# A change to a kernel

A Trainium2 kernel in Tile for eight cores. Each change is traced through the code before it is run; then its result is given, and at the end why.

## The inputs

From the reference program:

~~~python
kernel_name = 'mk_prb_d1_jaxref_r4_49d362'
~~~

The reference program's inputs, by name, type and shape, before any split over the cores:

~~~text
L0_attn_x: bfloat16 [4, 512, 512]
L0_attn_Win: bfloat16 [2048, 512]
L0_attn_Wconv: bfloat16 [1024, 1, 4]
L0_attn_bconv: bfloat16 [1024]
L0_attn_Wx: bfloat16 [160, 1024]
L0_attn_Wdt: bfloat16 [1024, 128]
L0_attn_bdt: bfloat16 [1024]
L0_attn_Wout: bfloat16 [512, 1024]
L0_attn_A_log: bfloat16 [1024, 16]
L0_attn_D: bfloat16 [1024]
L0_ffn_w_gating: bfloat16 [2, 512, 2048]
L0_ffn_w_linear: bfloat16 [2048, 512]
~~~

## The kernel

This version passes the check below.

~~~python
import concourse.bass as bass
import concourse.tile as tile
from concourse import mybir
from concourse.libnrt import PhysicalAddress, get_dma_mask_from_physical, logical_to_physical_core_id
from concourse.masks import make_identity
BF = mybir.dt.bfloat16
F16 = mybir.dt.float16
F32 = mybir.dt.float32
I16 = mybir.dt.int16
AF = mybir.ActivationFunctionType
ALU = mybir.AluOpType
POOL = mybir.EngineType.Pool
ORDERED = {mybir.EngineType.PE, mybir.EngineType.Activation, mybir.EngineType.DVE, POOL}
GROUPS = [list(range(8))]
L = 512
H = 512
NT = 4
ND = 4
N = 16
R = 128
NK = 8
TS = 384
EPS = 1e-5
S8 = 2.0 ** -8
RC = 1.5 * 2.0 ** 30
XC = 512 + 128
def input_shard_spec():
    b = ("core_a", "core_b")
    return {
        "L0_attn_x": (b, None, None),
        "L0_attn_Wconv": ("hbm", None, None),
        "L0_attn_bconv": ("hbm",),
        "L0_attn_Wx": (None, "hbm"),
        "L0_attn_Wdt": ("hbm", None),
        "L0_attn_bdt": ("hbm",),
        "L0_attn_Wout": (None, "hbm"),
        "L0_attn_A_log": ("hbm", None),
        "L0_attn_D": ("hbm",),
        "L0_ffn_w_gating": (None, None, "hbm"),
        "L0_ffn_w_linear": ("hbm", None),
    }
def _send(arm, cc, dst, src, peer_rank, sem):
    lg = arm.logical
    pp = logical_to_physical_core_id(lg - lg % 8 + peer_rank, arm.node_id_4, trn_type="TRN2")
    pa = PhysicalAddress.from_phys(pp)
    mask = get_dma_mask_from_physical(arm.pa.phys, pp)
    cc.remote_dma(dst, src, remote_sem=sem, pid=pa.pnc, routing_id=arm.pa.rid, dma_engine_mask=mask)
    return bin(mask).count("1")
def kernel(tc: tile.TileContext, ins: dict, outs: list) -> None:
    nc = tc.nc
    x_d, Win_d = ins["L0_attn_x"], ins["L0_attn_Win"]
    out_d = outs[0]
    half = nc.sync.partition_id() % 2
    with (
        tc.sbuf_pool(name="sb", bufs=1) as sb,
        tc.sbuf_pool(name="wk", bufs=2) as wk,
        tc.tile_pool(name="dr", bufs=1, space=bass.MemoryType.DRAM) as dr,
        tc.psum_pool(name="ps", bufs=2) as ps,
        tc.manual_schedule(engines=ORDERED),
    ):
        V, S, P, T = nc.vector, nc.scalar, nc.gpsimd, nc.tensor
        x = sb.tile([128, NT, H], BF, name="x")
        for h in range(2):
            nc.sync.dma_start(out=x[:, 2 * h:2 * h + 2], in_=x_d[0, 256 * h:256 * h + 256].rearrange("(t p) h -> p t h", p=128))
        win = sb.tile([128, 8, H], BF, name="win", tag="s1")
        nc.sync.dma_start(out=win[:, 0:4, :], in_=Win_d[bass.ds(half * 512, 512), :].rearrange("(t p) h -> p t h", p=128))
        wx = sb.tile([128, H], BF, name="wx")
        wx2 = sb.tile([32, H], BF, name="wx2")
        wcv = sb.tile([128, ND, 4], BF, name="wcv")
        smal = sb.tile([128, 3, ND], BF, name="smal")
        alog = sb.tile([128, ND, N], BF, name="alog")
        S.dma_start(out=wcv[:], in_=ins["L0_attn_Wconv"][:, :, :].rearrange("(t p) o k -> p t (o k)", p=128))
        for i, k in ((0, "L0_attn_bconv"), (1, "L0_attn_bdt"), (2, "L0_attn_D")):
            S.dma_start(out=smal[:, i, :], in_=ins[k][:].rearrange("(t p) -> p t", p=128))
        S.dma_start(out=wx[:], in_=ins["L0_attn_Wx"][0:128, :])
        S.dma_start(out=wx2[:], in_=ins["L0_attn_Wx"][128:160, :])
        S.dma_start(out=alog[:], in_=ins["L0_attn_A_log"][:, :].rearrange("(t p) n -> p t n", p=128))
        nc.sync.dma_start(out=win[:, 4:8, :], in_=Win_d[bass.ds(half * 512 + 1024, 512), :].rearrange("(t p) h -> p t h", p=128))
        wdt = sb.tile([128, ND, R], BF, name="wdt")
        nc.sync.dma_start(out=wdt[:], in_=ins["L0_attn_Wdt"][:, :].rearrange("(t p) r -> p t r", p=128))
        wg = sb.tile([128, 2, 4, 1024], BF, name="wg", tag="big")
        for g in range(2):
            nc.sync.dma_start(out=wg[:, g], in_=ins["L0_ffn_w_gating"][g].rearrange("(k p) f -> p k f", p=128))
        wl = sb.tile([128, NK, H], BF, name="wl")
        nc.sync.dma_start(out=wl[:], in_=ins["L0_ffn_w_linear"][:, :].rearrange("(k p) f -> p k f", p=128))
        wo = sb.tile([128, 4, H], BF, name="wo")
        nc.sync.dma_start(out=wo[:], in_=ins["L0_attn_Wout"][:, :].rearrange("(k p) f -> p k f", p=128))
        wz = sb.tile([128, 512], BF, name="wz", tag="s10")
        V.memset(wz[:], 0.0)
        idb = sb.tile([128, 128], BF, name="idb")
        make_identity(nc, idb[:])
        hsp = sb.tile([128, ND, L + 4], BF, name="hsp", tag="s5")
        P.memset(hsp[:, :, 0:4], 0.0)
        xp = sb.tile([128, XC], BF, name="xp")
        xr = sb.tile([128, XC], BF, name="xr")
        wcf = sb.tile([128, ND, 4], F32, name="wcf")
        sm = sb.tile([128, 3, ND], F32, name="sm")
        dgc = sb.tile([128, ND, 4, 128], BF, name="dgc", tag="s6")
        dgD = sb.tile([128, ND, 128], BF, name="dgD")
        NDA = 7
        dAs = [sb.tile([128, 2 * L], F32, name=f"dA{i}") for i in range(NDA)]
        for t_ in dAs:
            P.memset(t_[:, 0:L + 1:L], 0.0)
        warm = sb.tile([128, 1], F32, name="warm")
        P.memset(warm[:], 1.0)
        aneg = sb.tile([128, ND, N], F32, name="aneg")
        S.activation(warm[:], warm[:], AF.Sqrt)
        P.tensor_copy(wcf[:], wcv[:])
        P.tensor_copy(sm[:], smal[:])
        for d in (0, 2, 3):
            for k in range(4):
                P.tensor_scalar(dgc[:, d, k, :], idb[:], wcf[:, d, k:k + 1], None, ALU.mult)
        idh = sb.tile([128, 128], F16, name="idh")
        P.tensor_copy(idh[:], idb[:])
        idx = sb.tile([128, 128], BF, name="idx")
        P.tensor_scalar(idx[:], idb[:], 2.0 ** -17, None, ALU.mult)
        for d in range(ND):
            P.tensor_scalar(dgD[:, d, :], idb[:], sm[:, 2, d:d + 1], None, ALU.mult)
        def pst(tag, dt=F32, cols=L):
            return ps.tile([128, cols], dt, name=tag, tag=tag)
        def warmup(n):
            p = pst("mm")
            for _ in range(n):
                T.matmul(p[:], wz[:, 0:128], wz[:], start=True, stop=True)
        def transp(dst, srcs, ident, dt, eng, tag):
            p = pst(tag, dt)
            w = 0
            for s in srcs:
                rows = s.shape[0]
                T.transpose(p[:, w:w + rows], s, ident[:rows, :rows])
                w += rows
            src = p[:, :w]
            if len(dst.shape) == 3:
                src = src.rearrange("p (k t) -> p k t", k=dst.shape[1])
            if eng == "v":
                V.tensor_copy(dst, src)
            else:
                S.copy(dst, src)
        def qround(ap):
            v = ap.bitcast(I16)
            V.tensor_scalar(v, v, RC, RC, ALU.add, ALU.subtract)
        winT = sb.tile([128, 4, 1024], BF, name="winT")
        xnT = sb.tile([128, 4, L], BF, name="xnT", tag="s8")
        xqT = sb.tile([128, 4, L], F16, name="xqT", tag="s11")
        st = sb.tile([128, NT, 6], F32, name="st")
        mv = sb.tile([128, NT, 2], F32, name="mv")
        rs = sb.tile([128, NT], F32, name="rs")
        rs8 = sb.tile([128, NT], F32, name="rs8")
        xn = sb.tile([128, NT, H], BF, name="xn", tag="s3")
        xq = sb.tile([128, NT, H], F16, name="xq", tag="s4")
        wxT = sb.tile([128, ND, 160], BF, name="wxT")
        wdtT = sb.tile([128, 512], BF, name="wdtT")
        for h in (0, 1):
            hh = slice(2 * h, 2 * h + 2)
            for t in (2 * h, 2 * h + 1):
                V.bn_stats(st[:, t, :], x[:, t, :])
                V.bn_aggr(mv[:, t, :], st[:, t, :])
            V.tensor_scalar(rs[:, hh], mv[:, hh, 1], EPS, None, ALU.add)
            S.activation(rs[:, hh], rs[:, hh], AF.Sqrt)
        for t in range(NT):
            if t % 2 == 0:
                V.reciprocal(rs[:, t:t + 2], rs[:, t:t + 2])
            V.tensor_scalar(xn[:, t, :], x[:, t, :], mv[:, t, 0:1], rs[:, t:t + 1], ALU.subtract, ALU.mult)
        warmup(13)
        pwx = pst("mm", BF, 4 * 160)
        for d in range(ND):
            T.transpose(pwx[:, d * 160:d * 160 + 128], wx[:, d * 128:(d + 1) * 128], idb[:])
            T.transpose(pwx[:, d * 160 + 128:(d + 1) * 160], wx2[:, d * 128:(d + 1) * 128], idb[0:32, 0:32])
        S.copy(wxT[:].rearrange("p d c -> p (d c)"), pwx[:])
        pwi = ps.tile([128, 4, L], BF, name="db", tag="db")
        for k in range(4):
            for e in range(4):
                T.transpose(pwi[:, k, e * 128:(e + 1) * 128], win[:, e, k * 128:(k + 1) * 128], idb[:])
        for k in (0, 2):
            S.copy(winT[:, k:k + 2, 0:512], pwi[:, k:k + 2, :])
        pxn = ps.tile([128, 4, L], BF, name="db", tag="db")
        for t in range(NT):
            for k in range(4):
                T.transpose(pxn[:, k, t * 128:(t + 1) * 128], xn[:, t, k * 128:(k + 1) * 128], idb[:])
        warmup(4)
        for k in (0, 2):
            V.tensor_copy(xnT[:, k:k + 2, :], pxn[:, k:k + 2, :])
        S.activation(aneg[:], alog[:], AF.Exp)
        S.activation(warm[:], warm[:], AF.Silu)
        u = sb.tile([128, ND, L], BF, name="u")
        def hs(d, eng):
            p = pst("mm")
            for k in range(4):
                T.matmul(p[:], winT[:, k, d * 128:(d + 1) * 128], xnT[:, k, :], start=(k == 0), stop=(k == 3))
            if eng == "s":
                S.copy(hsp[:, d, 4:], p[:])
            else:
                V.tensor_copy(hsp[:, d, 4:], p[:])
        def conv(d):
            p = pst("y")
            for k in range(4):
                T.matmul(p[:], dgc[:, d, k, :], hsp[:, d, 1 + k:1 + k + L], start=(k == 0), stop=(k == 3))
            return p
        cva = sb.tile([128, L], F32, name="cva", tag="s7")
        def conv_ew(d, eng):
            a = cva[:]
            eng.tensor_scalar(a, hsp[:, d, 1:1 + L], wcf[:, d, 0:1], None, ALU.mult)
            for k in range(1, 4):
                eng.scalar_tensor_tensor(a, hsp[:, d, 1 + k:1 + k + L], wcf[:, d, k:k + 1], a, ALU.mult, ALU.add)
            return a
        def silu(d, p):
            S.activation(u[:, d, :], p, AF.Silu, bias=sm[:, 0, d:d + 1])
        wgq = wg[:].bitcast(F16)
        wlq = wl[:].bitcast(F16)
        def quant(eng, q, w):
            eng.tensor_scalar(q, w, S8, None, ALU.mult)
            v = w.bitcast(I16)
            eng.tensor_scalar(v, v, RC, RC, ALU.add, ALU.subtract)
        hs(1, "v")
        c1 = conv_ew(1, V)
        quant(V, wgq[:, 0], wg[:, 0])
        hs(0, "s")
        hs(2, "s")
        c0 = conv(0)
        silu(0, c0[:])
        hs(3, "s")
        c2 = conv(2)
        silu(2, c2[:])
        transp(wdtT[:], [wdt[:, d, :] for d in range(ND)], idb, BF, "v", "mm")
        c3 = conv(3)
        silu(1, c1)
        silu(3, c3[:])
        for k in range(2):
            transp(winT[:, k, 512:1024], [win[:, 4 + e, k * 128:(k + 1) * 128] for e in range(4)], idb, BF, "v", "mm")
        V.tensor_scalar(aneg[:], aneg[:], -1.0, None, ALU.mult)
        pa = ps.tile([128, 2, L], F32, name="db", tag="db")
        order = (0, 2, 1, 3)
        for d in order:
            T.matmul(pa[:, 0, :], wxT[:, d, 0:128], u[:, d, :], start=(d == 0), stop=(d == 3))
        for t in range(NT):
            for d in order:
                T.matmul(pa[:, 1, t * 32:(t + 1) * 32], u[:, d, t * 128:(t + 1) * 128], wxT[:, d, 128:160], start=(d == 0), stop=(d == 3))
        V.tensor_copy(xp[:, 0:512], pa[:, 0, :])
        V.tensor_copy(xp[:, 512:640], pa[:, 1, 0:128])
        for k in (2, 3):
            transp(winT[:, k, 512:1024], [win[:, 4 + e, k * 128:(k + 1) * 128] for e in range(4)], idb, BF, "s", "mm")
        V.tensor_scalar(rs8[:], rs[:], S8, None, ALU.mult)
        for t in range(NT):
            V.tensor_scalar(xq[:, t, :], x[:, t, :], mv[:, t, 0:1], rs8[:, t:t + 1], ALU.subtract, ALU.mult)
        qround(xq[:])
        with tc.collective(replica_groups=GROUPS, shared_outs=[xr[:]], sems=1, alternate_barrier_sems=True) as cc:
            for arm in tc.SwitchCoreId([POOL]):
                _send(arm, cc, xr[:], xp[:], (arm.logical % 8) ^ 1, cc.sems[0])
            cc.wait_inc(cc.sems[0], 16, acquire=[xr[:]], expected_ns=2000)
        sg = sb.tile([128, ND, L], BF, name="sg")
        def f_sg(d, act=False):
            p = pst("mm" if act else "y")
            for k in range(4):
                T.matmul(p[:], winT[:, k, 512 + d * 128:512 + (d + 1) * 128], xnT[:, k, :], start=(k == 0), stop=(k == 3))
            if act:
                S.activation(sg[:, d, :], p[:], AF.Silu)
            else:
                S.copy(sg[:, d, :], p[:])
        f_sg(0, True)
        f_sg(1, True)
        S.activation(warm[:], warm[:], AF.Softplus)
        dtin = sb.tile([128, L], BF, name="dtin", tag="s10")
        V.tensor_add(dtin[:], xp[:, 0:512], xr[:, 0:512])
        bt = sb.tile([128, NT, N], F32, name="bt")
        ctm = sb.tile([128, NT, N], BF, name="ctm")
        bc0 = xp[:, 512:640].rearrange("p (t n) -> p t n", t=NT)
        bc1 = xr[:, 512:640].rearrange("p (t n) -> p t n", t=NT)
        V.tensor_add(bt[:], bc0[:, :, 0:16], bc1[:, :, 0:16])
        V.tensor_add(ctm[:], bc0[:, :, 16:32], bc1[:, :, 16:32])
        ct = sb.tile([16, L], BF, name="ct")
        cdr = dr.tile([16, L], BF, name="cdr")
        cb = sb.tile([128, N, L], BF, name="cb")
        dg = sb.tile([128, NT, N, 128], BF, name="dg")
        for a, b in ((2, 4), (4, 8), (8, 16)):
            for t in range(NT):
                P.affine_select(dg[:, t, a:b, :], bt[:, t, a:b].unsqueeze(2).to_broadcast([128, b - a, 128]), [[0, b - a], [1, 128]],
                                ALU.is_equal, 0.0, base=0, channel_multiplier=-1)
        dt = sb.tile([128, ND, L], F32, name="dt", tag="s1")
        du = sb.tile([128, ND, L], BF, name="du")
        duT = sb.tile([128, NT, ND, 128], BF, name="duT")
        def dt_mm(d, tag):
            p = pst(tag)
            T.matmul(p[:], wdtT[:, d * 128:(d + 1) * 128], dtin[:], start=True, stop=True)
            return p
        def dt_act(d, p):
            S.activation(dt[:, d, :], p[:], AF.Softplus, bias=sm[:, 1, d:d + 1])
        def diag_b(n):
            for t in range(NT):
                V.tensor_scalar(dg[:, t, n, :], idb[:], bt[:, t, n:n + 1], None, ALU.mult)
        dt_act(0, dt_mm(0, "mm"))
        diag_b(0)
        diag_b(1)
        V.tensor_mul(du[:, 0, :], dt[:, 0, :], u[:, 0, :])
        pct = pst("mm", BF)
        for t in range(NT):
            T.transpose(pct[0:16, t * 128:(t + 1) * 128], ctm[:, t, :], idb[:])
        V.tensor_copy(ct[:], pct[0:16, :])
        nc.sync.dma_start(out=cdr[:], in_=ct[:])
        for n0 in range(0, N, 4):
            nc.sync.dma_start(out=cb[:, n0:n0 + 4, :], in_=cdr[n0:n0 + 4, :].unsqueeze(0).to_broadcast([128, 4, L]))
        gu = sb.tile([128, NK, L], F16, name="gu")
        up = sb.tile([128, NK, L], F16, name="up")
        woT = sb.tile([128, ND, H], BF, name="woT", tag="s6")
        ffo = sb.tile([128, NT, H], BF, name="ffo", tag="s4")
        yg = sb.tile([128, ND, L], BF, name="yg", tag="s5")
        part1 = sb.tile([128, 3 * H], BF, name="part1", tag="s3")
        part2 = sb.tile([128, H], BF, name="part2")
        zero = sb.tile([128, 8], F32, name="zero")
        P.memset(zero[:], 0.0)
        hl = sb.tile([128, 2, N], BF, name="hl")
        def f_in(g, j):
            p = pst("mm")
            for k in range(4):
                T.matmul(p[:], wgq[:, g, k, j * 128:(j + 1) * 128], xqT[:, k, :], start=(k == 0), stop=(k == 3))
            S.mul((gu, up)[g][:, j, :], p[:], 256.0)
        def f_xq(t):
            transp(xqT[:, :, t * 128:(t + 1) * 128], [xq[:, t, k * 128:(k + 1) * 128] for k in range(4)], idh, F16, "v", "mm")
        def f_gelu():
            S.activation(sg[:, 2:4], sg[:, 2:4], AF.Silu)
            for a in (0, 4):
                S.activation(gu[:, a:a + 4, :], gu[:, a:a + 4, :], AF.Gelu_apprx_tanh, scale=256.0)
        def f_act(a):
            V.tensor_mul(up[:, a:a + 4, :], up[:, a:a + 4, :], gu[:, a:a + 4, :])
            qround(up[:, a:a + 4, :])
        fd = {}
        def f_down(t, q):
            if q == 0:
                fd[t] = pst("mm")
                T.matmul(fd[t][:], idx[:], x[:, t, :], start=True, stop=False)
            for j in range(4 * q, 4 * q + 4):
                T.matmul(fd[t][:], up[:, j, t * 128:(t + 1) * 128], wlq[:, j, :], start=False, stop=(j == NK - 1))
            if q == 1:
                S.mul(ffo[:, t, :], fd[t][:], 65536.0)
        def f_wo(d):
            transp(woT[:, d, :], [wo[:, k, d * 128:(d + 1) * 128] for k in range(4)], idb, BF, "s", "mm")
        def g_du(d):
            P.tensor_mul(du[:, d, :], dt[:, d, :], u[:, d, :])
        def g_duT(d, eng="s"):
            transp(duT[:, :, d, :], [du[:, d, t * 128:(t + 1) * 128] for t in range(NT)], idb, BF, eng, "mm")
        items, groups = [], []
        for d in range(ND):
            for n0 in range(0, N, 2):
                items.append((d, list(range(n0, n0 + 2)), 0, L if d < 2 else TS, 0))
                if n0 % 4 == 0:
                    groups.append((d, list(range(n0, n0 + 4)), [len(items) - 1, len(items)]))
        for d in (2, 3):
            for ns in (range(0, 6), range(6, 11), range(11, 16)):
                items.append((d, list(ns), TS, L, 1))
                groups.append((d, list(ns), [len(items) - 1]))
        NI = len(items)
        gof = {i: g for g, (_, _, its) in enumerate(groups) for i in its}
        dbp, hhs, hcs, py, zeroed = {}, {}, {}, {}, {}
        def shape(i):
            d, ns, t0, t1, c = items[i]
            return d, ns, t0, t1, c, t1 - t0 + c
        def g_db(i):
            d, ns, t0, t1, c, w = shape(i)
            p = ps.tile([128, 1024], F32, name="db", tag="db")
            dbp[i] = p
            for j, n in enumerate(ns):
                for t in range(t0 // 128, t1 // 128):
                    a = j * w + c + t * 128 - t0
                    cuts = [a, 512, a + 128] if a < 512 < a + 128 else [a, a + 128]
                    for b, e in zip(cuts, cuts[1:]):
                        T.matmul(p[:, b:e], duT[:, t, d, :], dg[:, t, n, b - a:e - a], start=True, stop=True)
            if c:
                lo = sum(1 for j in range(len(ns)) if j * w < 512)
                for a, b in ((0, lo), (lo, len(ns))):
                    T.matmul(p[:, a * w:(b - 1) * w + 1:w], idb[:], hl[:, d - 2, ns[a]:ns[a] + b - a], start=True, stop=True)
        def g_exp(i):
            d, ns, t0, t1, c, w = shape(i)
            da = dAs[i % NDA]
            if zeroed.get(i % NDA, L) != w:
                S.copy(da[:, w:(len(ns) - 1) * w + 1:w], zero[:, 0:len(ns) - 1])
                zeroed[i % NDA] = w
            for j, n in enumerate(ns):
                S.activation(da[:, j * w + 1:(j + 1) * w], dt[:, d, t0 + 1 - c:t1], AF.Exp, scale=aneg[:, d, n:n + 1])
        def g_scan(i):
            d, ns, t0, t1, c, w = shape(i)
            g = gof[i]
            if i == groups[g][2][0]:
                hhs[g] = wk.tile([128, 2048], BF, name="hh", bufs=3)
            k = (i - groups[g][2][0]) * 2 * w
            m = len(ns) * w
            V.tensor_tensor_scan(hhs[g][:, k:k + m], dAs[i % NDA][:, 0:m], dbp[i][:, 0:m], 0.0, ALU.mult, ALU.add)
        def g_hc(g, eng):
            d, ns, its = groups[g]
            _, _, t0, t1, c, w = shape(its[0])
            m = len(ns)
            hv = hhs[g][:, 0:m * w].rearrange("p (n l) -> p n l", n=m)
            hcs[g] = wk.tile([128, 2048], BF, name="hc", bufs=3)
            if t1 == TS:
                eng.tensor_copy(hl[:, d - 2, ns[0]:ns[0] + m], hv[:, :, TS - 1])
            eng.tensor_mul(hcs[g][:, 0:m * (t1 - t0)].rearrange("p (n l) -> p n l", n=m), hv[:, :, c:], cb[:, ns[0]:ns[0] + m, t0:t1])
        def g_y(g):
            d, ns, its = groups[g]
            _, _, t0, t1, c, w = shape(its[0])
            l = t1 - t0
            if ns[0] == 0:
                py[d, t0] = pst("y")
                T.matmul(py[d, t0][:, 0:l], dgD[:, d, :], u[:, d, t0:t1], start=True, stop=False)
            for j, n in enumerate(ns):
                T.matmul(py[d, t0][:, 0:l], idb[:], hcs[g][:, j * l:(j + 1) * l], start=False, stop=(n == N - 1))
        def g_yg(d, t0, t1):
            V.tensor_mul(yg[:, d, t0:t1], py[d, t0][:, 0:t1 - t0], sg[:, d, t0:t1])
        po = {}
        def o_acc(t, d):
            if d is None:
                po[t] = pst("mm")
                T.matmul(po[t][:], idb[:], ffo[:, t, :], start=True, stop=False)
            else:
                T.matmul(po[t][:], yg[:, d, t * 128:(t + 1) * 128], woT[:, d, :], start=False, stop=(d == ND - 1))
        def o_out(t, eng):
            dst = part1[:, t * H:(t + 1) * H] if t < 3 else part2[:]
            (S.copy if eng is S else eng.tensor_copy)(dst, po[t][:])
        prt1 = sb.tile([128, 3 * H], BF, name="prt1", tag="s11")
        prt2 = sb.tile([128, H], BF, name="prt2", tag="s10")
        ev1 = sb.tile([128, 4 * 3 * H], BF, name="ev1", tag="big")
        ev2 = sb.tile([128, 4 * H], BF, name="ev2", tag="s8")
        def fill():
            xfill = x_d[0].rearrange("(p t) h -> p (t h)", p=128)
            for k in range(3):
                nc.sync.dma_start(out=ev1[:, k * 2048:(k + 1) * 2048], in_=xfill)
            nc.sync.dma_start(out=ev2[:], in_=xfill)
            nc.sync.dma_start(out=prt1[:], in_=xfill[:, 0:1536])
            nc.sync.dma_start(out=prt2[:], in_=xfill[:, 0:512])
        def links(arm, ranks):
            return sum(bin(get_dma_mask_from_physical(
                logical_to_physical_core_id(arm.logical - arm.logical % 8 + r, arm.node_id_4, trn_type="TRN2"), arm.pa.phys)).count("1") for r in ranks)
        units = {}
        def put(i, f, *a):
            units.setdefault(i, []).append((f, a))
        for d in range(1, ND):
            put(8 * d - 5, g_duT, d)
        put(12, g_yg, 0, 0, L)
        put(20, g_yg, 1, 0, L)
        put(28, g_yg, 2, 0, TS)
        put(3, V.tensor_scalar, wgq[:, 1], wg[:, 1], S8, None, ALU.mult)
        put(5, qround, wg[:, 1])
        put(8, V.tensor_scalar, wlq, wl[:], S8, None, ALU.mult)
        put(10, qround, wl[:])
        order = [(f_in, 0, j) for j in range(NK)] + [(f_in, 1, j) for j in range(NK)]
        for (f, *a), k in zip(order, (1, 2, 4, 5, 5, 6, 7, 8, 8, 9, 10, 10, 11, 12, 12, 13)):
            put(k, f, *a)
        put(13, f_gelu)
        put(18, f_act, 0)
        put(20, f_act, 4)
        for d, k in enumerate((21, 23, 25, 27)):
            put(k, f_wo, d)
        for k, (t, q) in zip((19, 21, 21, 22, 23, 24, 25, 26), ((0, 0), (0, 1), (1, 0), (1, 1), (2, 0), (2, 1), (3, 0), (3, 1))):
            put(k, f_down, t, q)
        for d in (None, 0, 1):
            put(28, o_acc, 0, d)
        put(29, o_acc, 0, 2)
        for d in (None, 0, 1, 2):
            put(29, o_acc, 1, d)
        LOOK = 6
        g_exp(0)
        f_sg(2)
        f_sg(3)
        g_duT(0, "v")
        f_xq(0)
        f_xq(1)
        g_db(0)
        f_xq(2)
        f_xq(3)
        g_db(1)
        pdt = {d: dt_mm(d, "y" if d < 3 else "mm") for d in (1, 2, 3)}
        for i in range(1, LOOK):
            g_exp(i)
        for d in (1, 2, 3):
            dt_act(d, pdt[d])
        def step(i):
            g_scan(i)
            g = gof[i]
            if i == groups[g][2][-1]:
                if g in (0, 3, 6):
                    g_du(g // 3 + 1)
                g_hc(g, V if g == 15 or g >= 18 else P)
            if i + 2 < NI:
                g_db(i + 2)
            for g in range(14):
                if groups[g][2][-1] + 3 == i:
                    g_y(g)
            if i + LOOK < NI:
                g_exp(i + LOOK)
            for f, a in units.get(i, ()):
                f(*a)
        for i in range(32):
            step(i)
        g_y(14)
        g_y(15)
        step(32)
        g_yg(3, 0, TS)
        for t in range(3):
            if t == 2:
                for d in (None, 0, 1, 2):
                    o_acc(t, d)
            o_acc(t, 3)
            o_out(t, S)
        fill()
        step(33)
        g_y(16)
        with tc.collective(replica_groups=GROUPS, shared_outs=[prt1[:], prt2[:], ev1[:], ev2[:]], sems=4, alternate_barrier_sems=True) as cc:
            def pair(prt, part, sem):
                for arm in tc.SwitchCoreId([POOL]):
                    me = arm.logical % 8
                    if me % 2:
                        _send(arm, cc, prt[:], part[:], me ^ 1, sem)
                    else:
                        if me == 0 and part is part1:
                            cc.wait_entry_barrier(synchronizes=[])
                        cc.wait_inc(sem, links(arm, [me ^ 1]), acquire=[prt[:]], expected_ns=2000)
            def gather(ev, width, sem):
                for arm in tc.SwitchCoreId([POOL]):
                    me = arm.logical % 8
                    if me == 0:
                        cc.wait_inc(sem, links(arm, [2, 4, 6]), acquire=[ev[:]])
                    elif me % 2 == 0:
                        _send(arm, cc, ev[:, me // 2 * width:(me // 2 + 1) * width], ev[:, 0:width], 0, sem)
            pair(prt1, part1, cc.sems[0])
            step(34)
            g_y(17)
            step(35)
            for d in (None, 0, 1):
                o_acc(3, d)
            g_y(18)
            V.tensor_add(ev1[:, 0:1536], prt1[:], part1[:])
            gather(ev1, 1536, cc.sems[1])
            for t in range(3):
                nc.sync.dma_start(out=out_d[:, t * 128:(t + 1) * 128, :].rearrange("b p h -> p b h"),
                                  in_=ev1[:].rearrange("p (b t h) -> p t b h", b=4, t=3)[:, t])
            step(36)
            g_yg(2, TS, L)
            g_y(19)
            step(37)
            g_y(20)
            o_acc(3, 2)
            g_y(21)
            g_yg(3, TS, L)
            o_acc(3, 3)
            o_out(3, V)
            pair(prt2, part2, cc.sems[2])
            V.tensor_add(ev2[:, 0:512], prt2[:], part2[:])
            gather(ev2, 512, cc.sems[3])
        nc.scalar.dma_start(out=out_d[:, TS:L, :].rearrange("b p h -> p b h"), in_=ev2[:].rearrange("p (b h) -> p b h", b=4))
~~~

## The check

Each version is built for the chip and then run in the instruction-level simulator with its race detector on. The run must end, and the outputs must be finite and agree with the reference within bounds. A version can fail by a data race, a semaphore race, a deadlock, NaN or inf, wrong values, a read of memory that it has not written, or a refusal by the build. The simulator fills memory that was never written with NaN and refuses most reads of bytes that still belong to an earlier tile. Tile gives a tile its slot at its first write; tiles of one tag take their slots in the order in which the code first writes them, while other ready work may be reordered; a deadlock over slots is found when the kernel is built.

## Change 1, to the kernel above

~~~diff
--- before.py
+++ after.py
@@ -445,10 +445,16 @@
         put(13, f_gelu)
         put(18, f_act, 0)
         put(20, f_act, 4)
-        for d, k in enumerate((21, 23, 25, 27)):
+        for d, k in enumerate((20, 22, 24, 27)):
             put(k, f_wo, d)
-        for k, (t, q) in zip((19, 21, 21, 22, 23, 24, 25, 26), ((0, 0), (0, 1), (1, 0), (1, 1), (2, 0), (2, 1), (3, 0), (3, 1))):
+        for k, (t, q) in zip((19, 21, 22, 23, 25, 26, 33, 34), ((0, 0), (0, 1), (1, 0), (1, 1), (2, 0), (2, 1), (3, 0), (3, 1))):
             put(k, f_down, t, q)
+        def keep_warm(n):
+            p = pst("mm")
+            for _ in range(n):
+                T.matmul(p[:], idb[:], winT[:, 0, 0:512], start=True, stop=True)
+        for k in range(14, 19):
+            put(k, keep_warm, 3)
         for d in (None, 0, 1):
             put(28, o_acc, 0, d)
         put(29, o_acc, 0, 2)
~~~

### Trace

1. The hunk, line by line.
- `f_wo` moves from steps 21, 23, 25, 27 to 20, 22, 24, 27. It touches PSUM tag "mm", `woT` (tag "s6"), `wo`, PE and ACT.
- `f_down` moves to 19, 21, 22, 23, 25, 26, 33, 34. It touches `fd[t]` (tag "mm"), `up`, `wlq`, `x`, `idx`, `ffo` (tag "s4"). The last two calls now fall after `fill()`, and the very last falls inside the second collective.
- New `keep_warm(3)` at steps 14 to 18: one "mm" tile each, reading `idb` and `winT[:, 0, 0:512]`.

2. `f_wo` inputs and output. `wo` is loaded by DMA at the top. `woT` shares "s6" with `dgc`, whose last reads are the `conv` matmuls before the step loop. First write is now step 20. First consumers: `put(28, o_acc, 0, d)` for d=0,1, step 29 for d=2, and `o_acc(t, 3)` after step 32 for d=3. The writers at 20, 22, 24, 27 all precede these in code, so the tracked read-after-write edges have writers. Closed.

3. Does `f_down` still follow its operands? `put(18, f_act, 0)` makes `up[:, 0:4]` before `f_down(0,0)` at 19, which reads j=0..3. `put(20, f_act, 4)` makes `up[:, 4:8]` before `f_down(0,1)` at 21. `wlq` is scaled at step 8 and rounded at step 10. The zip has eight steps for eight pairs, every t gets q=0 before q=1, so `fd[t]` exists when q=1 uses it.

4. Could "mm" (two slots, one bank each) jam in steps 19 to 27?
- 19: `g_duT(3)` takes and copies out a tile, then fd[0] opens.
- 20: `f_wo(0)` uses the other slot, released by its `S.copy`.
- 21: fd[0] closes, with `S.mul(ffo[:, 0])`.
- 22: `f_wo(1)` first (its put was registered first), then fd[1] opens; 23 closes it.
- 24: `f_wo(2)`. 25 and 26: fd[2]. 27: `f_wo(3)`.
At most one group is held open while another tile passes, so two slots suffice. The open fd bank is not shared with the transposes, and by the Trainium skill's PSUM page `first_mm` clears bits only in its own 2 KiB bank, so the partial sum of fd[0] survives step 20.

5. Steps 28 to 34. At 28 `po[0]` opens, at 29 `po[1]`; both slots are then held through step 32. Does anything ask for "mm" in 30 to 32? The units lists hold none there. After step 32: `o_acc(0,3)`, `o_out(0,S)` frees one; `o_acc(1,3)`, `o_out(1,S)` frees the other; at t=2 `po[2]` opens and is copied out by `o_out(2,S)`. Then `fill()`, then step 33 opens fd[3]. Its slot's last reader is one of those `S.copy` calls, already earlier in ACT order and dependent only on earlier PE work. No cycle.

6. Is fd[3] broken between 33 and 34? Between the halves come `g_y(16)` (tag "y") and `g_db(35)`, `g_db(36)` (tag "db"): other banks. Step 34 finishes with j=4..7 and `S.mul(ffo[:, 3, :])`. `po[3]` opens only after step 35, in the other slot or after fd[3] is read, and `o_acc(3, None)` reads `ffo[:, 3, :]`, written earlier in code. No other step needed ffo[3] sooner: step 28 reads ffo[0], 29 reads ffo[1], the t=2 loop reads ffo[2].

7. Does `fill()` or a peer's write destroy what fd[3] reads? `ev1` is in "big" over `wg`, `ev2` in "s8" over `xnT`, `prt1` in "s11" over `xqT`, `prt2` in "s10" over `dtin`. fd[3] reads `idx`, `x`, `up`, `wl`: each has a tag of its own. The fill DMA reads DRAM `x_d`, not the SBUF `x`. The second collective's remote sends target only the four shared tiles. Closed.

8. The ACT instruction in the collective. `S.mul` reads PSUM fd[3] and writes SBUF `ffo`; ACT may do both. It waits only on step 34's matmuls, which wait on nothing from the pair exchange: `pair(prt1...)` waits sit on POOL. PE before them in step 34 has `g_db(36)`, needing the `db` slot of scan 34 on DVE, which precedes DVE's `prt1` add. `g_hc` in step 34 is group 18, on V, so no POOL wait enters.

9. `keep_warm`. Operands are bf16 SBUF; stationary 128x128, moving 512 columns, output 512 fp32, one bank. `idb` is made at the start. `winT[:, 0, 0:512]` is written by the first `S.copy(winT[:, k:k + 2, 0:512]...)` and never rewritten. Each matmul has start and stop, result unread, so nothing reads stale PSUM. At step 14 its slot waits on the ACT evacuation of an `f_in` from steps 12 or 13; that ACT work needs only earlier work. At 19 `g_duT(3)` reuses the bank after PE's own writes, in order, since matmuls complete in program order, and the transposes overwrite it fully before the copy.

10. Nothing found fails. The riskiest move is fd[3] at 33/34 across the collective; it closes on `o_acc(3, None)` being reached only after `step(35)`, and on `o_out(0..2, S)` freeing both "mm" slots before step 33. The arithmetic is unchanged. Forecast: it passes.

Verdict before the run: it passes the check (chance of passing: 93 in 100).

### Result

The version passed the check.

## Why change 1 passed

A near version deadlocked:

~~~text
concourse.bass_interp.DeadlockException: Deadlock detected!
Tile ev1_992 (needed by I-1832, InstDMACopy from kernel.py::423) is waiting for a slot of tag 'big' of pool 'sb' (bufs=1); all of that tag's slots are held by wg_129.
Tile ev2_993 (needed by I-1835, InstDMACopy from kernel.py::424) is waiting for a slot of tag 's8' of pool 'sb' (bufs=1); all of that tag's slots are held by xnT_192.
Tile dtin_932 (needed by I-933, InstTensorTensor from kernel.py::263) is waiting for a slot of tag 's10' of pool 'sb' (bufs=1); all of that tag's slots are held by wz_136.
If the tiles on a line above must be live at the same time, raise bufs= for their tag or give some of them another tag.
[cut]
~~~

From that version to this one:

~~~diff
--- before.py
+++ after.py
@@ -450,6 +450,10 @@
         for k, (t, q) in zip((19, 21, 22, 23, 25, 26, 33, 34), ((0, 0), (0, 1), (1, 0), (1, 1), (2, 0), (2, 1), (3, 0), (3, 1))):
             put(k, f_down, t, q)
+        def keep_warm(n):
+            p = pst("mm")
+            for _ in range(n):
+                T.matmul(p[:], idb[:], winT[:, 0, 0:512], start=True, stop=True)
         for k in range(14, 19):
-            put(k, warmup, 3)
+            put(k, keep_warm, 3)
         for d in (None, 0, 1):
             put(28, o_acc, 0, d)
~~~

The easiest break is the operand of the filler matmuls. `wz` carries tag "s10" with `bufs=1`, and `dtin` takes that slot at `V.tensor_add(dtin[:], ...)`, long before the steps. A tile keeps its slot until its last reader is done. The near version put `warmup` at steps 14 to 18, and `warmup` reads `wz`. So `wz` stays held until those matmuls run. `ORDERED` keeps PE in code order, and `dt_mm(0, "mm")`, which reads `dtin`, stands ahead of them: `dtin` waits for `wz`, PE waits for `dtin`, and the release waits for PE. The message names that link: "dtin_932 ... waiting for a slot of tag 's10' ... held by wz_136". Its `ev1`/`wg` and `ev2`/`xnT` lines are likely consequences, since `f_in` and `f_sg(2)`, `f_sg(3)` also follow `dt_mm(0)` on PE.

`T.matmul(p[:], idb[:], winT[:, 0, 0:512], ...)` avoids this: `idb` and `winT` are given no shared tag, so their long lives hold nobody back. The earlier `warmup(13)` and `warmup(4)` calls stay harmless because they precede `dtin`. The rule comes from the code and the message.

On a chip. No chip run of this version is shown, and a pass in the simulator leaves that open.

The trace in hindsight. The forecast was right. Step 9 came nearest: it shows that `idb` and `winT` are written early, but never asks whose slot a late read would hold, and step 10 ranks fd[3] as the riskiest move instead. The near run shows the operand of the filler was a real risk.
Step 6 is false in "Between the halves come `g_y(16)` (tag "y") and `g_db(35)`": step 33 issues `g_db(35)` before its units open fd[3], so only `g_y(16)` and `g_db(36)` lie between. Step 8 is false, as to the arrivals, in "`pair(prt1...)` waits sit on POOL": `cc.wait_inc` executes nothing by default and holds this core's later reads and writes of `prt1`. Step 9 is false in saying that the transposes overwrite the bank "fully": the four bf16 transposes of `g_duT(3)` fill 1 KiB of the 2 KiB bank, which is all that the copy reads. None of these alters the outcome. The pass settles the slot doubts of steps 4 and 5 for the build.

To carry over. When filler matmuls are added late in an ordered PE queue, check that no operand shares a single-slot tag with a tile first written earlier and read earlier on that queue.
